# A change to a kernel

A Trainium2 kernel in raw Bass. Each change is traced through the code before it is run; then its result is given, and at the end why.

## The reference

~~~python
import numpy as np
import jax
import jax.numpy as jnp
def _softmax(x, axis=-1):
    return jax.nn.softmax(x, axis=axis)
def _gelu(x):
    return jax.nn.gelu(x, approximate=True)
def _silu(x):
    return jax.nn.silu(x)
def _sigmoid(x):
    return jax.nn.sigmoid(x)
def _layernorm(x, axis=-1, eps=1e-05):
    m = jnp.mean(x, axis=axis, keepdims=True)
    v = jnp.var(x, axis=axis, keepdims=True)
    return (x - m) / jnp.sqrt(v + eps)
def _scatter_add(tgt, idx, src, axis=0):
    return tgt.at[idx].add(src)
def _segment_sum(src, seg, n):
    return jax.ops.segment_sum(src, seg, n)
kernel_name = 'mk_adj_resnorm_d1_adj_r2_cd0312'
def setup_inputs(seed: int=0):
    np.random.seed(seed)
    _w = jnp.asarray
    def _rec_inputs():
        import jax
        import jax.numpy as jnp
        _gk = jax.random.key(seed)
        x = -0.000929 + 1 * jax.random.normal(jax.random.fold_in(_gk, 1), (2048, 256), jnp.float32)
        _a = jax.random.bernoulli(jax.random.fold_in(_gk, 2), 0.00390625, (2048, 2048))
        _af = _a.astype(jnp.float32)
        _af = _af * jax.random.uniform(jax.random.fold_in(_gk, 3), (2048, 2048), jnp.float32, 0.05, 5.22011)
        adj = _af
        return (x, adj)
    x, adj = _rec_inputs()
    def _L0_gnn_setup():
        import jax, jax.numpy as jnp
        import numpy as np
        N = 1024
        HID = 256
        H = 8
        key = jax.random.key(seed)
        ks = jax.random.split(key, 8)
        x = jax.random.normal(ks[0], (N, HID), dtype=jnp.float32)
        sp = jax.random.normal(ks[1], (N, N), dtype=jnp.float32)
        zero_mask = jax.random.uniform(ks[2], (N, N)) < 0.2
        spatial_encoding = jnp.where(zero_mask, 0.0, sp)
        edge_encoding = jax.random.normal(ks[3], (N, N), dtype=jnp.float32)
        s = 1.0 / np.sqrt(HID)
        Wq = jax.random.normal(ks[4], (HID, HID * H), dtype=jnp.float32) * s
        Wk = jax.random.normal(ks[5], (HID, HID * H), dtype=jnp.float32) * s
        Wv = jax.random.normal(ks[6], (HID, HID * H), dtype=jnp.float32) * s
        Wout = jax.random.normal(ks[7], (HID * H, HID), dtype=jnp.float32) * (1.0 / np.sqrt(HID * H))
        return {'x': x, 'spatial_encoding': spatial_encoding, 'edge_encoding': edge_encoding, 'Wq': Wq, 'Wk': Wk, 'Wv': Wv, 'Wout': Wout}
    _L0_gnn_all = _L0_gnn_setup()
    _L0_gnn_in = {k: v for k, v in _L0_gnn_all.items() if k in ('Wq', 'Wk', 'Wv', 'Wout')}
    del _L0_gnn_all
    return {'x': x, 'adj': adj, 'L0_gnn_Wq': _L0_gnn_in['Wq'], 'L0_gnn_Wk': _L0_gnn_in['Wk'], 'L0_gnn_Wv': _L0_gnn_in['Wv'], 'L0_gnn_Wout': _L0_gnn_in['Wout']}
def reference(x, adj, L0_gnn_Wq, L0_gnn_Wk, L0_gnn_Wv, L0_gnn_Wout):
    import jax
    import jax.numpy as jnp
    def _L0_gnn_ref(x, spatial_encoding, edge_encoding, Wq, Wk, Wv, Wout):
        import jax, jax.numpy as jnp
        import numpy as np
        N = 1024
        HID = 256
        H = 8
        n, d = x.shape
        h = Wq.shape[1] // d
        scale = d ** (-0.5)
        q = (x @ Wq).reshape(h, n, d)
        k = (x @ Wk).reshape(h, n, d)
        v = (x @ Wv).reshape(h, n, d)
        a = jnp.einsum('hnd,hmd->hnm', q, k) * scale
        a = a + spatial_encoding + edge_encoding
        mask = spatial_encoding == 0.0
        a = jnp.where(mask, -1000000.0, a)
        a = jax.nn.softmax(a, axis=-1)
        a = jnp.where(mask, 0.0, a)
        out = jnp.einsum('hnm,hmd->hnd', a, v)
        out = out.transpose(1, 0, 2).reshape(n, h * d)
        return out @ Wout
    x = _layernorm(x + _L0_gnn_ref(x, adj, adj, L0_gnn_Wq, L0_gnn_Wk, L0_gnn_Wv, L0_gnn_Wout), axis=-1)
    return x
_drawn_inputs = setup_inputs
def setup_inputs(seed=0):
    import zlib
    import numpy as np
    out = dict(_drawn_inputs(seed))
    spreads = {}
    factors = {}
    for name, (base, spread) in spreads.items():
        noise = np.random.default_rng([zlib.crc32(name.encode()), seed]).standard_normal(out[name].shape)
        drawn = base * np.exp(spread * noise) if base else spread * noise
        out[name] = jnp.asarray(drawn.astype(out[name].dtype))
    for name, factor in factors.items():
        out[name] = (out[name] * factor).astype(out[name].dtype)
    return out
~~~

## The kernel

This version passes the check below. Parts that the changes do not touch are left out, as marked.

~~~python
from contextlib import ExitStack
import concourse.bass as bass
from concourse import mybir
F32 = mybir.dt.float32
F32R = mybir.dt.float32r
U8 = mybir.dt.uint8
ALU = mybir.AluOpType
ACT = mybir.ActivationFunctionType
AX_X = mybir.AxisListType.X
P = 128
BANK = 512
HI, LO = 0, 1
BIG = 2.0 ** 100
FLOOR = -1.0e6
NO_FLOOR = -(2.0 ** 120)
LOWEST = -3.0e38
EPS = 1e-5
QUAD, QUADS = 32, 4
LAG = 3
RING = 6
SLOTS = 5
LO_EVERY = 2
def graph_attention_layernorm(nc, x, adj, wq, wk, wv, wout, out):
    N, D = x.shape
    H = wq.shape[1] // D
    C = N // (N // H)
    R = N // H
    KC = D // P
    HALVES = R // P
    TILES = C * HALVES
    BANKS = N // BANK
    TPB = BANK // P
    CHUNKS = N // P
    ALL = H * TILES
    SCALE = float(D) ** -0.5
    assert C == H and KC == 2 and HALVES == 2 and BANKS == 4 and BANK == KC * R and TILES == 16
    with ExitStack() as ctx:
        def sem(name):
            return ctx.enter_context(nc.semaphore(name))
        def sbuf(name, shape, dt=F32, where=ctx):
            return where.enter_context(nc.sbuf_tensor(name, shape, dt))
        m_dram = nc.dram_tensor("m_dram", [TILES, P, N], F32, kind="Internal").ap()
        y_acc = sbuf("y_acc", [P, TILES, D])
        ident = sbuf("ident", [P, P])
        k_split = sbuf("k_split", [P, 2, KC, N], F32R)
        v_split = sbuf("v_split", [P, CHUNKS, 2, D], F32R)
        q_split = [sbuf(f"q_split{i}", [P, 2, KC, R], F32R) for i in range(2)]
        vt_split = [sbuf(f"vt_split{i}", [P, 2, KC, R], F32R) for i in range(2)]
        before = ExitStack()
        raw_places = []
        for i in range(SLOTS + 1):
            sbuf(f"high_place{i}", [P, KC, D], where=before)
            raw_places.append(sbuf(f"raw_w{i}", [P, KC, D], where=before))
        sbuf("high_place_x", [P, HALVES, D], where=before)
        raw_x = sbuf("raw_x", [P, HALVES, D], where=before)
        raw_slot, raw_wout = raw_places[:SLOTS], raw_places[SLOTS]
        before.close()
        w_slot = [sbuf(f"w_slot{i}", [P, 2, KC, D], F32R) for i in range(SLOTS)]
        w_out = sbuf("w_out", [P, 2, KC, D], F32R)
        x_t = sbuf("x_t", [P, 2, KC, R], F32R)
        m_sb = [sbuf(f"m_sb{i}", [P, N]) for i in range(2)]
        t_p = sbuf("t_p", [P, N])
        blocks = [sbuf(f"blocks{i}", [P, N]) for i in range(2)]
        p_turned = sbuf("p_turned", [P, N])
        p_split = [sbuf(f"p_split{i}", [P, 2, N], F32R) for i in range(2)]
        ONE_PLACE = TILES - 2
        adj_place = [blocks[1][:, i * BANK:(i + 1) * BANK] for i in range(BANKS)]
        def turned_place(tau):
            return blocks[(tau - ONE_PLACE + 1) % 2 if tau >= ONE_PLACE else 0]
        def turned_before(tau):
            return tau - 1 if tau < ONE_PLACE else tau - 2 if tau > ONE_PLACE else None
        by_pool, by_dve = {}, {}
        for a in range(TILES * BANKS):
            t, q = divmod(a, BANKS)
            kind = by_pool if q in ((2,) if t == 0 else (1, 2, 3)) else by_dve
            kind[a] = len(kind) + 1
        def mark_before(a):
            earlier = [e for e in by_pool if e < a and e % BANKS % 2 == a % BANKS % 2]
            return max(earlier) if earlier else None
        zero_mark = [sbuf(f"zero_mark{i}", [P, BANK], U8) for i in range(3)]
        small = sbuf("small", [P, 180])
        taken = [0]
        def part_of_small(n):
            taken[0] += n
            return small[:, taken[0] - n:taken[0]]
        maxima = part_of_small(TILES * (BANKS + 1)).rearrange("p (t b) -> p t b", t=TILES)
        neg_max, row_sum, floor_exp, rdenom, count, no_mask = (part_of_small(TILES) for _ in range(6))
        chunk_count = part_of_small(BANKS)
        ln = sbuf("ln", [P, 144])
        bn = ln[:, 0:6]
        mean_var = ln[:, 8:8 + 2 * TILES].rearrange("p (t s) -> p t s", s=2)
        var_eps, std, rstd, newton, inv = (ln[:, 64 + i * TILES:64 + (i + 1) * TILES] for i in range(5))
        y_bank = [ctx.enter_context(nc.psum_tensor(f"y_bank{i}", [P, BANK], F32)) for i in range(2)]
        bank = [ctx.enter_context(nc.psum_tensor(f"bank{i}", [P, BANK], F32)) for i in range(RING)]
        ident_filled, ident_ready = sem("ident_filled"), sem("ident_ready")
        x_loaded = sem("x_loaded")
        w_loaded = [sem(f"w_loaded{i}") for i in range(SLOTS)]
        w_hi, w_lo = sem("w_hi"), sem("w_lo")
        wout_loaded, wout_hi, wout_lo = sem("wout_loaded"), sem("wout_hi"), sem("wout_lo")
        y_loaded = [sem(f"y_loaded{i}") for i in range(2)]
        projected, proj_hi = sem("projected"), sem("proj_hi")
        scores_done = sem("scores_done")
        emptied = [sem(f"emptied{i}") for i in range(RING)]
        max_ready, exp_done, floor_done = sem("max_ready"), sem("exp_done"), sem("floor_done")
        turned = sem("turned")
        shuffled = [sem(f"shuffled{i}") for i in range(QUADS)]
        p_hi, p_lo = sem("p_hi"), sem("p_lo")
        denom_ready, rdenom_ready = sem("denom_ready"), sem("rdenom_ready")
        y_done, y_half, y_added = sem("y_done"), sem("y_half"), sem("y_added")
        adj_loaded = [sem(f"adj_loaded{i}") for i in range(4)]
        marked, m_scaled, m_by_pool, m_by_dve = sem("marked"), sem("m_scaled"), sem("m_by_pool"), sem("m_by_dve")
        counted, floor_part, floors = sem("counted"), sem("floor_part"), sem("floors")
        m_stored = [sem(f"m_stored{i}") for i in range(2)]
        m_loaded = [sem(f"m_loaded{i}") for i in range(2)]
        bn_ready, mv_ready, ln_var, ln_std = sem("bn_ready"), sem("mv_ready"), sem("ln_var"), sem("ln_std")
        ln_step, normed, stored = sem("ln_step"), sem("normed"), sem("stored")
        adj_rows = adj.rearrange("(f p c) j -> c f p j", f=HALVES, c=C)
        x_pairs = x.rearrange("(f p c) e -> c p f e", f=HALVES, c=C)
        out_tokens = out.rearrange("(f p c) e -> f p c e", f=HALVES, c=C)
        y_tokens = y_acc[:].rearrange("p (c f) e -> p f c e", f=HALVES)
        TERMS = [(a, b, k) for k in range(KC) for a, b in ((HI, HI), (HI, LO), (LO, HI))]
        home, nth, fills = {}, {}, [0] * RING
        def give_home(key):
            r = len(home) % RING
            fills[r] += 1
            home[key] = (r, fills[r])
            if key[0] != "s":
                nth[key] = len(nth)
        w_order = {}
        def in_order(key):
            give_home(key)
            if key[0] in ("k", "q", "vt"):
                w_order[key] = len(w_order)
        LAST_Q = 2 * (C - 2)
        TURN_X = LAST_Q + 1
        FIRST_V = {(0, 3): (("vt", 0), ("vt", 1)), (1, 0): (("v", 0), ("vt", 2)), (1, 1): (("v", 1), ("vt", 3)),
                   (1, 2): (("v", 2), ("vt", 4)), (1, 3): (("v", 3), ("vt", 5)), (2, 0): (("v", 4), ("vt", 6)),
                   (2, 1): (("v", 5), ("vt", 7)), (2, 2): (("v", 6),), (2, 3): (("v", 7),)}
        LATER_V = {(1, 2): (("vt", 0),), (1, 3): (("vt", 1),), (2, 0): (("v", 0), ("vt", 2), ("v", 1), ("vt", 3)),
                   (2, 1): (("v", 2), ("vt", 4)), (2, 2): (("v", 3), ("vt", 5)), (2, 3): (("v", 4), ("vt", 6)),
                   (3, 0): (("v", 5), ("vt", 7)), (3, 1): (("v", 6), ("v", 7))}
        FIRST_K = {(0, 0): (4, 5), (0, 1): (6, 7)}
        NEXT_K = {(TILES - 1, 0): (0,), (TILES - 1, 1): (1, 2), (TILES - 1, 2): (3, 4), (TILES - 1, 3): (5, 6)}
        def due(tau, b):
            h, t = divmod(tau, TILES)
            if h >= H:
                return
            for c in FIRST_K.get((t, b), ()) if h == 0 else ((C - 1,) if (t, b) == (0, 0) else ()):
                yield "k", h, c
            if t % 2 == 0 and t <= LAST_Q and b == (2 if tau == 0 else 1):
                yield "q", h, t // 2 + 1
            for kind, c in (LATER_V if h else FIRST_V).get((t, b), ()):
                yield kind, h, c
            if h + 1 < H:
                if (t, b) == (TURN_X, 3):
# ... lines 156 to 160 left out
        def keys_due(tau):
            return tau % TILES == TILES - 1 and tau < ALL - 1
        START = (("k", 0, 0), ("k", 0, 1), ("q", 0, 0), ("k", 0, 2), ("k", 0, 3))
        in_order(("x", 0))
        for key in START:
            in_order(key)
        for tau in range(ALL):
# ... lines 168 to 172 left out
        W_FROM = {"k": wk, "q": wq, "vt": wv}
        LAST_TILES = ALL - 2
        EARLY_NORM = TILES - 4
        NORM_PARTS = [slice(0, EARLY_NORM), slice(EARLY_NORM, TILES - 2), slice(TILES - 2, TILES)]
        FIRST_NORM = slice(0, 3)
        def q_slot(h, c):
            return q_split[(h * C + c) % 2]
        def halves(bank_ap):
            return bank_ap[:].rearrange("p (o r) -> p o r", o=2)
        def place_of(key, part):
            kind, h = key[0], key[1]
            if kind == "x":
                return x_t[:, part]
            if kind == "k":
                return k_split[:, part, :, key[2] * R:(key[2] + 1) * R]
            if kind == "q":
                return q_slot(h, key[2])[:, part]
            if kind == "vt":
                return vt_split[key[2] % 2][:, part]
            return v_split[:, key[2] * HALVES:(key[2] + 1) * HALVES, part, :]
        def w_of(key):
            return w_slot[w_order[key] % SLOTS]
        def w_columns(n):
            kind, _, c = w_keys[n]
            return W_FROM[kind].rearrange("(k p) n -> p k n", p=P)[:, :, c * D:(c + 1) * D]
        def rows_of(w, h):
            return w[h * R:(h + 1) * R, :].rearrange("(a p) e -> p a e", p=P)
        def quad(i):
            return slice(i * QUAD, (i + 1) * QUAD)
        def m_piece(a):
            t, q = divmod(a, BANKS)
            rows = BANK // C
            return m_sb[t % 2][:].rearrange("p (c r) -> p c r", c=C)[:, :, q * rows:(q + 1) * rows]
        def moved_by_sync(tau):
            return QUADS - 1 if tau < ALL - 1 else QUADS // 2
        def by_chunk(ap):
            return ap.rearrange("p (j i b) -> p j i b", i=QUADS, b=QUAD)
        with nc.Block() as block:
            @block.sync
            def _(sp):
                def load_x(h):
                    if h:
                        sp.wait_ge(projected, nth["q", h - 1, C - 1] + 1)
                    sp.dma_start(raw_x[:], rows_of(x, h)).then_inc(x_loaded, 16)
                def load_w(n):
                    sp.dma_start(raw_slot[n % SLOTS][:], w_columns(n)).then_inc(w_loaded[n % SLOTS], 16)
                def load_wout(h):
                    if h:
                        sp.wait_ge(projected, nth["v", h - 1, C - 1] + 1)
                    sp.dma_start(raw_wout[:], rows_of(wout, h)).then_inc(wout_loaded, 16)
                def m_of(a):
                    if a in by_pool:
                        sp.wait_ge(m_by_pool, by_pool[a])
                    else:
                        sp.wait_ge(m_by_dve, by_dve[a])
                def load_adj(t, q):
                    if t >= TILES:
                        return
                    if t:
                        m_of((t - 1) * BANKS + q)
                    sp.dma_start(adj_place[q], adj_rows[t // 2, t % 2][:, q * BANK:(q + 1) * BANK]
                                 ).then_inc(adj_loaded[q], 16)
                def store_m(t):
                    for a in (t * BANKS, t * BANKS + 2, t * BANKS + 3):
                        m_of(a)
                    if t >= 2:
                        sp.wait_ge(m_stored[t % 2], 16 * (t // 2))
                    sp.dma_start(m_dram[t], m_sb[t % 2][:]).then_inc(m_stored[t % 2], 16)
                def load_y(c):
                    if c >= 2:
                        sp.wait_ge(y_loaded[c % 2], 16 * (c // 2))
                    sp.dma_start(y_acc[:, c * HALVES:(c + 1) * HALVES], x_pairs[c]).then_inc(y_loaded[c % 2], 16)
                def shuffle(tau, i):
                    if i == 0:
                        sp.wait_ge(turned, tau + 1)
                    if tau:
                        sp.wait_ge(p_lo, 4 * (tau - 1) + i + 1)
                    for j in range(moved_by_sync(tau)):
                        sp.dma_start(p_turned[quad(j), i * BANK:(i + 1) * BANK],
                                     turned_place(tau)[quad(i), j * BANK:(j + 1) * BANK]).then_inc(shuffled[i], 16)
                load_x(0)
                load_w(1)
# ... lines 255 to 281 left out
                def store_out(first, stop):
                    for f in range(HALVES):
                        sp.dma_start(out_tokens[f][:, first:stop], y_tokens[:, f, first:stop]).then_inc(stored, 16)
# ... lines 285 to 293 left out
            def _(pe):
                def own(key):
                    r, fill = home[key]
                    if fill > 1:
                        pe.wait_ge(emptied[r], fill - 1)
                    return bank[r]
                def wait_emptied(key):
                    r, fill = home[key]
                    pe.wait_ge(emptied[r], fill)
                def project(key, left, right):
                    dst = own(key)
                    for o in range(2):
                        for i, (a, b, k) in enumerate(TERMS):
                            mm = nc.tensor.matmul(dst[:, o * R:(o + 1) * R], left[:, a, k, o * P:(o + 1) * P],
                                                  right[:, b, k, :], start=(i == 0), stop=(i == len(TERMS) - 1))
                    mm.then_inc(projected, 1)
                def project_x(key):
                    wait_emptied(("x", key[1]))
                    pe.wait_ge(w_lo, w_order[key] + 1)
                    project(key, w_of(key), x_t)
                def project_v(key):
                    kind, h, c = key
                    pe.wait_ge(wout_lo, h + 1)
                    wait_emptied(("vt", h, c))
                    project(key, vt_split[c % 2], w_out)
                def turn_x(h):
                    dst = own(("x", h))
                    pe.wait_ge(x_loaded, 16 * (h + 1))
                    for kc in range(KC):
                        for f in range(HALVES):
                            mm = nc.tensor.transpose(dst[:, kc * R + f * P:kc * R + (f + 1) * P],
                                                     raw_x[:, f, kc * P:(kc + 1) * P], ident[:])
                    mm.then_inc(projected, 1)
                def scores(tau, b):
# ... lines 328 to 336 left out
                    for i, (a, kk, k) in enumerate(TERMS):
                        mm = nc.tensor.matmul(dst[:], q[:, a, k, f * P:(f + 1) * P],
                                              k_split[:, kk, k, b * BANK:(b + 1) * BANK],
                                              start=(i == 0), stop=(i == len(TERMS) - 1))
                    mm.then_inc(scores_done, 1)
                def values_hi(tau, g):
# ... lines 343 to 354 left out
                def values_lo(tau, first, last):
                    y = y_bank[tau % 2]
                    if first == 0:
                        pe.wait_ge(p_lo, 4 * (tau + 1))
                    for j in range(TPB * first, TPB * (last + 1)):
                        mm = nc.tensor.matmul(y[:, 0:D], p_split[tau % 2][:, LO, j * P:(j + 1) * P],
                                              v_split[:, j, HI], start=False, stop=(j == CHUNKS - 1))
                    if last == BANKS - 1:
                        mm.then_inc(y_done, 1)
                def values(tau, g):
                    values_hi(tau, g)
                    if tau % TILES == TILES - 1 and tau < ALL - 1:
                        values_lo(tau, g, g)
                    elif g % LO_EVERY == LO_EVERY - 1:
                        values_lo(tau, g + 1 - LO_EVERY, g)
# ... lines 370 to 373 left out
                for tau in range(ALL + LAG):
                    for g in range(BANKS):
# ... lines 376 to 379 left out
                        for key in due(tau, g):
                            if key[0] == "x":
                                turn_x(key[1])
                            elif key[0] == "v":
                                project_v(key)
                            else:
                                project_x(key)
                    if LAST_TILES <= tau < ALL:
                        for g in range(BANKS):
                            values(tau - LAG, g)
            @block.gpsimd
            def _(pool):
                nc.gpsimd.memset(t_p[:, 0:P], 1.0).then_inc(ident_filled, 1)
                pool.wait_ge(ident_filled, 1)
                nc.gpsimd.affine_select(out=ident[:], in_=t_p[:, 0:P], compare_op=ALU.is_equal, fill=0.0, base=0,
                                        pattern=[[-1, P]], channel_multiplier=1).then_inc(ident_ready, 1)
                split = [0]
                def lo_w(upto):
                    while split[0] < min(upto, len(w_keys)):
                        n = split[0]
                        split[0] = n + 1
                        w = w_slot[n % SLOTS]
                        pool.wait_ge(w_hi, n + 1)
                        nc.gpsimd.tensor_tensor(w[:, LO], raw_slot[n % SLOTS][:], w[:, HI].bitcast(F32),
                                                ALU.subtract).then_inc(w_lo, 1)
                def lo_wout(h):
                    pool.wait_ge(wout_hi, h + 1)
                    nc.gpsimd.tensor_tensor(w_out[:, LO], raw_wout[:], w_out[:, HI].bitcast(F32),
                                            ALU.subtract).then_inc(wout_lo, 1)
                def lo_p(tau, i):
                    hi, lo = (by_chunk(p_split[tau % 2][:, part])[:, :, i, :] for part in (HI, LO))
                    pool.wait_ge(p_hi, 4 * tau + i + 1)
                    nc.gpsimd.tensor_tensor(lo, p_turned[:, i * BANK:(i + 1) * BANK].rearrange(
                        "p (j b) -> p j b", b=QUAD), hi.bitcast(F32), ALU.subtract).then_inc(p_lo, 1)
                def add_adj(t, q):
                    a = t * BANKS + q
                    pool.wait_ge(m_scaled, by_pool[a])
                    nc.gpsimd.tensor_tensor(m_piece(a), m_piece(a), adj_place[q].rearrange("p (r c) -> p c r", c=C),
                                            ALU.add).then_inc(m_by_pool, 1)
                lo_w(3)
                for key in START:
                    lo_w(w_order[key] + 4)
                    if key == START[2]:
                        add_adj(0, 2)
                for tau in range(ALL + LAG):
                    t = tau % TILES
                    for b in range(BANKS):
                        if keys_due(tau) and b < 2:
                            for key in due(tau, b):
                                lo_w(w_order[key] + 3)
                        if 2 <= tau < ALL + 2 and b < 2:
                            lo_p(tau - 2, 2 * b)
                            if tau < ALL + 1:
                                lo_p(tau - 2, 2 * b + 1)
                        if tau + 1 < TILES and b:
                            add_adj(t + 1, b)
                        for key in due(tau, b):
                            if key in w_order:
                                lo_w(w_order[key] + 3)
                        if t == 0 and tau < ALL and b == (1 if tau == 0 else BANKS - 1):
                            lo_wout(tau // TILES)
            @block.scalar
            def _(act):
                split = [0]
                def hi_w(upto):
                    while split[0] < min(upto, len(w_keys)):
                        n = split[0]
                        split[0] = n + 1
                        w = w_slot[n % SLOTS]
                        act.wait_ge(w_loaded[n % SLOTS], 16 * (n // SLOTS + 1))
                        nc.scalar.activation(w[:, HI], raw_slot[n % SLOTS][:], ACT.Copy).then_inc(w_hi, 1)
                def load_w(n):
                    if n < len(w_keys):
                        if n >= SLOTS:
                            act.wait_ge(projected, nth[w_keys[n - SLOTS]] + 1)
                        act.dma_start(raw_slot[n % SLOTS][:], w_columns(n)).then_inc(w_loaded[n % SLOTS], 16)
                def hi_wout(h):
                    act.wait_ge(wout_loaded, 16 * (h + 1))
                    nc.scalar.activation(w_out[:, HI], raw_wout[:], ACT.Copy).then_inc(wout_hi, 1)
                def hi_of(key):
                    act.wait_ge(projected, nth[key] + 1)
                    nc.scalar.activation(place_of(key, HI), halves(bank[home[key][0]]), ACT.Copy,
                                         scale=SCALE / 2 if key[0] == "q" else 1.0).then_inc(proj_hi, 1)
                def exp_tile(tau):
                    t = tau % TILES
                    act.wait_ge(max_ready, tau + 1)
                    nc.scalar.activation(t_p[:], t_p[:], ACT.Exp, bias=neg_max[:, t:t + 1], scale=1.0,
                                         accum_out=row_sum[:, t:t + 1]).then_inc(exp_done, 1)
                    nc.scalar.activation(floor_exp[:, t:t + 1], maxima[:, t, BANKS:BANKS + 1], ACT.Exp,
                                         bias=neg_max[:, t:t + 1], scale=1.0).then_inc(floor_done, 1)
                def hi_p(tau, i):
                    if i == 0 and tau >= 2:
                        act.wait_ge(y_done, tau - 1)
                    act.wait_ge(shuffled[i], 64 * (tau + 1))
                    nc.scalar.activation(by_chunk(p_split[tau % 2][:, HI])[:, :, i, :],
                                         p_turned[:, i * BANK:(i + 1) * BANK].rearrange("p (j b) -> p j b", b=QUAD),
                                         ACT.Copy).then_inc(p_hi, 1)
                def sqrt_of(part, tiles):
                    act.wait_ge(ln_var, part + 1)
                    nc.scalar.activation(std[:, tiles], var_eps[:, tiles], ACT.Sqrt).then_inc(ln_std, 1)
                def load_m(tau):
                    if tau < TILES + 2:
                        act.wait_ge(m_stored[tau % 2], 16 * TILES // 2)
                    act.dma_start(m_sb[tau % 2][:], m_dram[tau % TILES]).then_inc(m_loaded[tau % 2], 16)
                def scale_mark(t, q):
                    a = t * BANKS + q
                    if t >= 2:
                        act.wait_ge(m_stored[t % 2], 16 * (t // 2))
                        act.wait_ge(max_ready, t - 1)
                    act.wait_ge(marked, a + 1)
                    nc.scalar.activation(m_piece(a), zero_mark[q % 2][:].rearrange("p (r c) -> p c r", c=C), ACT.Copy,
                                         scale=-BIG).then_inc(m_scaled, 1)
                def shuffle(tau, i):
                    if i == 0:
                        act.wait_ge(turned, tau + 1)
                    if tau:
                        act.wait_ge(p_lo, 4 * (tau - 1) + i + 1)
                    for j in range(moved_by_sync(tau), QUADS):
                        act.dma_start(p_turned[quad(j), i * BANK:(i + 1) * BANK],
                                      turned_place(tau)[quad(i), j * BANK:(j + 1) * BANK]).then_inc(shuffled[i], 16)
                def projected_of(tau, b):
                    for key in due(tau, b):
                        hi_of(key)
                        if key in w_order:
                            load_w(w_order[key] + SLOTS)
                            hi_w(w_order[key] + 3)
                load_w(0)
                hi_w(1)
                hi_of(("x", 0))
                hi_w(3)
                for key in START:
                    hi_of(key)
                    load_w(w_order[key] + SLOTS)
                    hi_w(w_order[key] + 4)
                    if key == START[2]:
                        scale_mark(0, 2)
                for tau in range(ALL + LAG):
                    h, t = divmod(tau, TILES)
                    if 1 <= tau <= ALL:
                        exp_tile(tau - 1)
                    if TILES <= tau + 1 < ALL:
                        load_m(tau + 1)
                    for b in range(BANKS):
                        if keys_due(tau) and b < 2:
                            projected_of(tau, b)
                        if 2 <= tau < ALL + 2 and b < 2:
                            hi_p(tau - 2, 2 * b)
                            hi_p(tau - 2, 2 * b + 1)
                        if tau + 1 < TILES and b:
                            scale_mark(t + 1, b)
                        if not (keys_due(tau) and b < 2):
                            projected_of(tau, b)
                        if tau == ALL and b == 1:
                            sqrt_of(0, NORM_PARTS[0])
                        if 1 <= tau <= ALL and b == 2:
                            for i in range(QUADS):
                                shuffle(tau - 1, i)
                        if t == 0 and tau < ALL and b == (1 if tau == 0 else BANKS - 1):
                            hi_wout(h)
                sqrt_of(1, NORM_PARTS[1])
                sqrt_of(2, NORM_PARTS[2])
            @block.vector
            def _(dve):
                def lo_of(key):
                    r = home[key][0]
                    dve.wait_ge(proj_hi, nth[key] + 1)
                    hi = place_of(key, HI).bitcast(F32)
                    if key[0] == "q":
                        nc.vector.scalar_tensor_tensor(out=place_of(key, LO), in0=halves(bank[r]), scalar=SCALE / 2,
                                                       in1=hi, op0=ALU.mult, op1=ALU.subtract
                                                       ).then_inc(emptied[r], 1)
                    else:
                        nc.vector.tensor_tensor(place_of(key, LO), halves(bank[r]), hi, ALU.subtract
                                                ).then_inc(emptied[r], 1)
                def score(tau, b):
                    r, t = home["s", tau, b][0], tau % TILES
                    dve.wait_ge(scores_done, BANKS * tau + b + 1)
                    if b == 0 and tau >= TILES:
                        dve.wait_ge(m_loaded[tau % 2], 16 * (tau // 2 - TILES // 2 + 1))
                    if b == 0 and tau:
                        dve.wait_ge(turned, tau)
                    if tau < TILES and b == 0:
                        dve.wait_ge(m_by_pool, max(n for a, n in by_pool.items() if a // BANKS == tau))
                        dve.wait_ge(m_by_dve, max(n for a, n in by_dve.items() if a // BANKS == tau))
                    nc.vector.tensor_tensor_reduce(out=t_p[:, b * BANK:(b + 1) * BANK], in0=bank[r][:],
                                                   in1=m_sb[tau % 2][:, b * BANK:(b + 1) * BANK], scale=2.0,
                                                   scalar=LOWEST, op0=ALU.add, op1=ALU.max,
                                                   accum_out=maxima[:, t, b:b + 1]).then_inc(emptied[r], 1)
                def row_max(tau):
                    t = tau % TILES
                    for b in range(BANKS):
                        r, fill = home["s", tau, b]
                        dve.wait_ge(emptied[r], fill)
                    if tau < TILES:
                        dve.wait_ge(floors, tau + 1)
                    nc.vector.tensor_reduce(neg_max[:, t:t + 1], maxima[:, t], AX_X, ALU.max,
                                            negate=True).then_inc(max_ready, 1)
                def turn(tau):
                    if tau and turned_before(tau) is not None:
                        for i in range(QUADS):
                            dve.wait_ge(shuffled[i], 64 * (turned_before(tau) + 1))
                    elif tau:
                        dve.wait_ge(m_by_pool, len(by_pool))
                        dve.wait_ge(m_by_dve, len(by_dve))
                    dve.wait_ge(exp_done, tau + 1)
                    nc.vector.transpose(turned_place(tau)[:].rearrange("p (q j b) -> p j q b", q=QUADS, b=QUAD),
                                        t_p[:].rearrange("p (j q b) -> p j q b", q=QUADS, b=QUAD)
                                        ).then_inc(turned, 1)
                def denominator(tau):
                    t = tau % TILES
                    dve.wait_ge(floor_done, tau + 1)
                    nc.vector.tensor_scalar(row_sum[:, t:t + 1], floor_exp[:, t:t + 1], count[:, t:t + 1],
                                            row_sum[:, t:t + 1], ALU.mult, ALU.add).then_inc(denom_ready, 1)
                    dve.wait_ge(denom_ready, tau + 1)
                    nc.vector.reciprocal(rdenom[:, t:t + 1], row_sum[:, t:t + 1]).then_inc(rdenom_ready, 1)
                def add_y(tau):
                    t = tau % TILES
                    y = y_acc[:, t, :]
                    if tau < TILES and t % HALVES == 0:
                        dve.wait_ge(y_loaded[t // HALVES % 2], 16 * (t // HALVES // 2 + 1))
                    dve.wait_ge(rdenom_ready, tau + 1)
                    dve.wait_ge(y_done, tau + 1)
                    nc.vector.scalar_tensor_tensor(out=y, in0=y_bank[tau % 2][:, 0:D], scalar=rdenom[:, t:t + 1], in1=y,
                                                   op0=ALU.mult, op1=ALU.add).then_inc(y_half, 1)
                    dve.wait_ge(y_half, tau + 1)
                    nc.vector.scalar_tensor_tensor(out=y, in0=y_bank[tau % 2][:, D:2 * D], scalar=rdenom[:, t:t + 1],
                                                   in1=y, op0=ALU.mult, op1=ALU.add).then_inc(y_added, 1)
                def build(t, q):
                    a = t * BANKS + q
                    mark = zero_mark[q % 2 if a in by_pool else 2]
                    dve.wait_ge(adj_loaded[q], 16 * (t + 1))
                    if t:
                        dve.wait_ge(counted, t)
                    if a in by_pool and mark_before(a) is not None:
                        dve.wait_ge(m_scaled, by_pool[mark_before(a)])
                    if a in by_dve and by_dve[a] > 1:
                        dve.wait_ge(m_by_dve, by_dve[a] - 1)
                    nc.vector.tensor_scalar(mark[:], adj_place[q], 0.0, None, ALU.is_equal, ALU.add,
                                            accum_out=chunk_count[:, q:q + 1]).then_inc(marked, 1)
                    if a in by_dve:
                        if t >= 2:
                            dve.wait_ge(m_stored[t % 2], 16 * (t // 2))
                        dve.wait_ge(marked, a + 1)
                        nc.vector.scalar_tensor_tensor(
                            out=m_piece(a), in0=mark[:].rearrange("p (r c) -> p c r", c=C), scalar=-BIG,
                            in1=adj_place[q].rearrange("p (r c) -> p c r", c=C),
                            op0=ALU.mult, op1=ALU.add).then_inc(m_by_dve, 1)
                    if q == BANKS - 1:
                        dve.wait_ge(marked, a + 1)
                        nc.vector.tensor_reduce(count[:, t:t + 1], chunk_count, AX_X, ALU.add).then_inc(counted, 1)
                        dve.wait_ge(counted, t + 1)
                        nc.vector.tensor_scalar(no_mask[:, t:t + 1], count[:, t:t + 1], 0.0, NO_FLOOR,
                                                ALU.is_equal, ALU.mult).then_inc(floor_part, 1)
                        dve.wait_ge(floor_part, t + 1)
                        nc.vector.tensor_scalar(maxima[:, t, BANKS:BANKS + 1], no_mask[:, t:t + 1], FLOOR, None,
                                                ALU.add).then_inc(floors, 1)
                def moments(t):
                    dve.wait_ge(y_added, (H - 1) * TILES + t + 1)
                    if t:
                        dve.wait_ge(mv_ready, t)
                    nc.vector.bn_stats(bn, y_acc[:, t, :]).then_inc(bn_ready, 1)
                    dve.wait_ge(bn_ready, t + 1)
                    nc.vector.bn_aggr(mean_var[:, t, :], bn).then_inc(mv_ready, 1)
                def all_vars(part, tiles):
                    dve.wait_ge(mv_ready, tiles.stop)
                    nc.vector.tensor_scalar(var_eps[:, tiles], mean_var[:, tiles, 1], EPS, None,
                                            ALU.add).then_inc(ln_var, 1)
                def inverse_std(part, tiles):
                    dve.wait_ge(ln_std, part + 1)
                    nc.vector.reciprocal(rstd[:, tiles], std[:, tiles]).then_inc(ln_step, 1)
                    dve.wait_ge(ln_step, 5 * part + 1)
                    nc.vector.tensor_tensor(newton[:, tiles], rstd[:, tiles], rstd[:, tiles],
                                            ALU.mult).then_inc(ln_step, 1)
                    dve.wait_ge(ln_step, 5 * part + 2)
                    nc.vector.tensor_tensor(inv[:, tiles], newton[:, tiles], var_eps[:, tiles],
                                            ALU.mult).then_inc(ln_step, 1)
                    dve.wait_ge(ln_step, 5 * part + 3)
                    nc.vector.tensor_scalar(newton[:, tiles], inv[:, tiles], -0.5, 1.5, ALU.mult,
                                            ALU.add).then_inc(ln_step, 1)
                    dve.wait_ge(ln_step, 5 * part + 4)
                    nc.vector.tensor_tensor(inv[:, tiles], newton[:, tiles], rstd[:, tiles],
                                            ALU.mult).then_inc(ln_step, 1)
                    dve.wait_ge(ln_step, 5 * part + 5)
                def normalise(tiles):
                    for t in range(tiles.start, tiles.stop):
                        nc.vector.tensor_scalar(y_acc[:, t, :], y_acc[:, t, :], mean_var[:, t, 0:1], inv[:, t:t + 1],
                                                ALU.subtract, ALU.mult).then_inc(normed, 1)
                def lo_p(tau, i):
                    hi, lo = (by_chunk(p_split[tau % 2][:, part])[:, :, i, :] for part in (HI, LO))
                    dve.wait_ge(p_hi, 4 * tau + i + 1)
                    nc.vector.tensor_tensor(lo, p_turned[:, i * BANK:(i + 1) * BANK].rearrange(
                        "p (j b) -> p j b", b=QUAD), hi.bitcast(F32), ALU.subtract).then_inc(p_lo, 1)
                lo_of(("x", 0))
                for q in range(BANKS):
# ... lines 674 to 715 left out
_INS = ["x", "adj", "L0_gnn_Wq", "L0_gnn_Wk", "L0_gnn_Wv", "L0_gnn_Wout"]
def kernel(**inputs):
# ... lines 718 to 722 left out
    for name in _INS:
        a = _np.ascontiguousarray(inputs[name])
        arrays[f"in_{name}_dram"] = a
        args.append(nc.dram_tensor(f"in_{name}_dram", a.shape, mybir.dt.from_np(a.dtype), kind="ExternalInput").ap())
    args.append(nc.dram_tensor("out_0_dram", inputs["x"].shape, F32, kind="ExternalOutput").ap())
# ... lines 728 to 731 left out
~~~

## The check

Each version is built for the chip and then run in the instruction-level simulator with its race detector on. The run must end, and the outputs must be finite and agree with the reference within bounds. A version can fail by a data race, a semaphore race, a deadlock, NaN or inf, wrong values, a read of memory that it has not written, or a refusal by the build. The simulator fills memory that was never written with NaN and refuses most reads of bytes that still belong to an earlier tile. The race detector takes semaphore waits and drains, with what follows from them, as order. Queue order serves between TensorE's matmuls and transposes, except in the row-tile case below; on another engine it does not order a compute instruction's write after an earlier compute instruction's read, whatever the distance. It also counts as data races, when nothing orders them, two engines on one PSUM bank and 32-partition quadrant, reads included; two matmuls from different row tiles of one tiling mode into one bank and quadrant; and two Pool instructions in which different Q7 cores both read or both write the same 16 partitions, the cores being counted from each operand's start partition. A wait on an engine's compute instruction covers its earlier compute instructions. Most reads of SBUF or PSUM bytes last written under another tensor's name are refused, padding included.

## Change 1, to the kernel above

~~~diff
--- before.py
+++ after.py
@@ -4,6 +4,7 @@
 F32 = mybir.dt.float32
 F32R = mybir.dt.float32r
 U8 = mybir.dt.uint8
+I8 = mybir.dt.int8
 ALU = mybir.AluOpType
 ACT = mybir.ActivationFunctionType
 AX_X = mybir.AxisListType.X
@@ -69,16 +70,25 @@
             return blocks[(tau - ONE_PLACE + 1) % 2 if tau >= ONE_PLACE else 0]
         def turned_before(tau):
             return tau - 1 if tau < ONE_PLACE else tau - 2 if tau > ONE_PLACE else None
+        small = sbuf("small", [P, 180])
+        ACT_MARKS = (1, 2)
+        big_count = sbuf("big_count", [P, len(ACT_MARKS)])
+        def marked_by_act(a):
+            return a // BANKS > 0 and a % BANKS in ACT_MARKS
         by_pool, by_dve = {}, {}
         for a in range(TILES * BANKS):
             t, q = divmod(a, BANKS)
             kind = by_pool if q in ((2,) if t == 0 else (1, 2, 3)) else by_dve
             kind[a] = len(kind) + 1
+        nth_mark, nth_signed = {}, {}
+        for a in range(TILES * BANKS):
+            kind = nth_signed if marked_by_act(a) else nth_mark
+            kind[a] = len(kind) + 1
         def mark_before(a):
-            earlier = [e for e in by_pool if e < a and e % BANKS % 2 == a % BANKS % 2]
+            earlier = [e for e in by_pool if e < a and not marked_by_act(e) and e % BANKS % 2 == a % BANKS % 2]
             return max(earlier) if earlier else None
         zero_mark = [sbuf(f"zero_mark{i}", [P, BANK], U8) for i in range(3)]
-        small = sbuf("small", [P, 180])
+        signs = sbuf("signs", [P, BANK], I8)
         taken = [0]
         def part_of_small(n):
             taken[0] += n
@@ -86,6 +96,7 @@
         maxima = part_of_small(TILES * (BANKS + 1)).rearrange("p (t b) -> p t b", t=TILES)
         neg_max, row_sum, floor_exp, rdenom, count, no_mask = (part_of_small(TILES) for _ in range(6))
         chunk_count = part_of_small(BANKS)
+        big = sbuf("big", [P, 1])
         ln = sbuf("ln", [P, 144])
         bn = ln[:, 0:6]
         mean_var = ln[:, 8:8 + 2 * TILES].rearrange("p (t s) -> p t s", s=2)
@@ -108,6 +119,8 @@
         denom_ready, rdenom_ready = sem("denom_ready"), sem("rdenom_ready")
         y_done, y_half, y_added = sem("y_done"), sem("y_half"), sem("y_added")
         adj_loaded = [sem(f"adj_loaded{i}") for i in range(4)]
+        big_filled = sem("big_filled")
+        signed, unscaled = sem("signed"), sem("unscaled")
         marked, m_scaled, m_by_pool, m_by_dve = sem("marked"), sem("m_scaled"), sem("m_by_pool"), sem("m_by_dve")
         counted, floor_part, floors = sem("counted"), sem("floor_part"), sem("floors")
         m_stored = [sem(f"m_stored{i}") for i in range(2)]
@@ -389,6 +402,7 @@
                             values(tau - LAG, g)
             @block.gpsimd
             def _(pool):
+                nc.gpsimd.memset(big[:], BIG).then_inc(big_filled, 1)
                 nc.gpsimd.memset(t_p[:, 0:P], 1.0).then_inc(ident_filled, 1)
                 pool.wait_ge(ident_filled, 1)
                 nc.gpsimd.affine_select(out=ident[:], in_=t_p[:, 0:P], compare_op=ALU.is_equal, fill=0.0, base=0,
@@ -414,8 +428,11 @@
                 def add_adj(t, q):
                     a = t * BANKS + q
                     pool.wait_ge(m_scaled, by_pool[a])
-                    nc.gpsimd.tensor_tensor(m_piece(a), m_piece(a), adj_place[q].rearrange("p (r c) -> p c r", c=C),
-                                            ALU.add).then_inc(m_by_pool, 1)
+                    adj_piece = adj_place[q].rearrange("p (r c) -> p c r", c=C)
+                    if marked_by_act(a):
+                        nc.gpsimd.tensor_tensor(m_piece(a), adj_piece, m_piece(a), ALU.subtract).then_inc(m_by_pool, 1)
+                    else:
+                        nc.gpsimd.tensor_tensor(m_piece(a), m_piece(a), adj_piece, ALU.add).then_inc(m_by_pool, 1)
                 lo_w(3)
                 for key in START:
                     lo_w(w_order[key] + 4)
@@ -486,9 +503,24 @@
                     if t >= 2:
                         act.wait_ge(m_stored[t % 2], 16 * (t // 2))
                         act.wait_ge(max_ready, t - 1)
-                    act.wait_ge(marked, a + 1)
+                    act.wait_ge(marked, nth_mark[a])
                     nc.scalar.activation(m_piece(a), zero_mark[q % 2][:].rearrange("p (r c) -> p c r", c=C), ACT.Copy,
                                          scale=-BIG).then_inc(m_scaled, 1)
+                def mark_zeros(t, q):
+                    a = t * BANKS + q
+                    if t >= 2:
+                        act.wait_ge(m_stored[t % 2], 16 * (t // 2))
+                        act.wait_ge(max_ready, t - 1)
+                    act.wait_ge(adj_loaded[q], 16 * (t + 1))
+                    if nth_signed[a] > 1:
+                        act.wait_ge(m_scaled, by_pool[max(e for e in nth_signed if e < a)])
+                        act.wait_ge(counted, t)
+                    nc.scalar.activation(signs[:], adj_place[q], ACT.Sign).then_inc(signed, 1)
+                    act.wait_ge(signed, nth_signed[a])
+                    nc.scalar.activation(m_piece(a), signs[:].bitcast(U8).rearrange("p (r c) -> p c r", c=C), ACT.Relu,
+                                         scale=-BIG, bias=big[:],
+                                         accum_out=big_count[:, ACT_MARKS.index(q):ACT_MARKS.index(q) + 1]
+                                         ).then_inc(m_scaled, 1)
                 def shuffle(tau, i):
                     if i == 0:
                         act.wait_ge(turned, tau + 1)
@@ -503,6 +535,7 @@
                         if key in w_order:
                             load_w(w_order[key] + SLOTS)
                             hi_w(w_order[key] + 3)
+                act.wait_ge(big_filled, 1)
                 load_w(0)
                 hi_w(1)
                 hi_of(("x", 0))
@@ -525,7 +558,10 @@
                         if 2 <= tau < ALL + 2 and b < 2:
                             hi_p(tau - 2, 2 * b)
                             hi_p(tau - 2, 2 * b + 1)
-                        if tau + 1 < TILES and b:
+                        if tau + 1 < TILES and b == 1:
+                            for q in ACT_MARKS:
+                                mark_zeros(t + 1, q)
+                        if tau + 1 < TILES and b and b not in ACT_MARKS:
                             scale_mark(t + 1, b)
                         if not (keys_due(tau) and b < 2):
                             projected_of(tau, b)
@@ -604,8 +640,28 @@
                     dve.wait_ge(y_half, tau + 1)
                     nc.vector.scalar_tensor_tensor(out=y, in0=y_bank[tau % 2][:, D:2 * D], scalar=rdenom[:, t:t + 1],
                                                    in1=y, op0=ALU.mult, op1=ALU.add).then_inc(y_added, 1)
+                def sum_counts(t):
+                    dve.wait_ge(marked, max(n for e, n in nth_mark.items() if e // BANKS == t))
+                    nc.vector.tensor_reduce(count[:, t:t + 1], chunk_count, AX_X, ALU.add).then_inc(counted, 1)
+                    dve.wait_ge(counted, t + 1)
+                    nc.vector.tensor_scalar(no_mask[:, t:t + 1], count[:, t:t + 1], 0.0, NO_FLOOR,
+                                            ALU.is_equal, ALU.mult).then_inc(floor_part, 1)
+                    dve.wait_ge(floor_part, t + 1)
+                    nc.vector.tensor_scalar(maxima[:, t, BANKS:BANKS + 1], no_mask[:, t:t + 1], FLOOR, None,
+                                            ALU.add).then_inc(floors, 1)
                 def build(t, q):
                     a = t * BANKS + q
+                    if marked_by_act(a):
+                        if q == max(ACT_MARKS):
+                            dve.wait_ge(m_scaled, by_pool[a])
+                            if t:
+                                dve.wait_ge(counted, t)
+                            nc.vector.tensor_scalar(chunk_count[:, ACT_MARKS[0]:ACT_MARKS[-1] + 1], big_count[:],
+                                                    1.0 / BIG, None, ALU.mult).then_inc(unscaled, 1)
+                            dve.wait_ge(unscaled, t)
+                        if q == BANKS - 1:
+                            sum_counts(t)
+                        return
                     mark = zero_mark[q % 2 if a in by_pool else 2]
                     dve.wait_ge(adj_loaded[q], 16 * (t + 1))
                     if t:
@@ -619,20 +675,13 @@
                     if a in by_dve:
                         if t >= 2:
                             dve.wait_ge(m_stored[t % 2], 16 * (t // 2))
-                        dve.wait_ge(marked, a + 1)
+                        dve.wait_ge(marked, nth_mark[a])
                         nc.vector.scalar_tensor_tensor(
                             out=m_piece(a), in0=mark[:].rearrange("p (r c) -> p c r", c=C), scalar=-BIG,
                             in1=adj_place[q].rearrange("p (r c) -> p c r", c=C),
                             op0=ALU.mult, op1=ALU.add).then_inc(m_by_dve, 1)
                     if q == BANKS - 1:
-                        dve.wait_ge(marked, a + 1)
-                        nc.vector.tensor_reduce(count[:, t:t + 1], chunk_count, AX_X, ALU.add).then_inc(counted, 1)
-                        dve.wait_ge(counted, t + 1)
-                        nc.vector.tensor_scalar(no_mask[:, t:t + 1], count[:, t:t + 1], 0.0, NO_FLOOR,
-                                                ALU.is_equal, ALU.mult).then_inc(floor_part, 1)
-                        dve.wait_ge(floor_part, t + 1)
-                        nc.vector.tensor_scalar(maxima[:, t, BANKS:BANKS + 1], no_mask[:, t:t + 1], FLOOR, None,
-                                                ALU.add).then_inc(floors, 1)
+                        sum_counts(t)
                 def moments(t):
                     dve.wait_ge(y_added, (H - 1) * TILES + t + 1)
                     if t:
~~~

### Trace

1. The diff, hunk by hunk.
- `I8` alias.
- `small` is allocated earlier; new `big_count` [P,2] and `signs` [P,512] I8; `marked_by_act`, `nth_mark`, `nth_signed`; `mark_before` skips ACT pieces.
- `big` [P,1]; semaphores `big_filled`, `signed`, `unscaled`.
- Pool: memset of `big`; `add_adj` gets a subtract form.
- ACT: `scale_mark` waits `nth_mark[a]`; new `mark_zeros`; a wait on `big_filled`; at b == 1 both ACT pieces are made, and `scale_mark` remains for q = 3.
- DVE: `sum_counts` is split out; `build` handles q = 1, 2 for t > 0 by rescaling `big_count` into `chunk_count`.

2. Space, bytes per partition. y_acc 16384, ident 512, k_split 32768, v_split 32768, q_split 8192, vt_split 8192, w_slot/w_out/x_t 28672, m_sb 16384, t_p 8192, blocks 16384, p_turned 8192, p_split 32768 give 209408. zero_mark 1536, small 720 and ln 576 make 212240. The new tensors add 8 + 512 + 4 = 524, so 212764. The Trainium skill puts usable SBUF at about 208 KiB, so next to nothing remains. Rounding each tensor to 32 bytes gives 209408 + 736 + 32 + 1536 + 512 + 32 + 576 = 212832; rounding to 64 gives 212928. The 32-byte rounding fits, narrowly. The temporary `before` places (14 × 2048 = 28672) are exactly covered by w_slot, w_out and x_t, so none of the new names lands on raw weights.

3. Arithmetic. adj is 0 or a value from 0.05 up. Sign gives 0 or 1 as int8, and the same bits as U8 are 0 or 1 (a -1 would read as 255). Relu(-BIG·s + BIG) gives BIG at s = 0 and 0 at s = 1 (or 255). Pool then computes `adj_piece - m_piece`: -BIG at a zero, adj elsewhere. The old form, -BIG·mark + adj, gives the same. Is the operand order right? The call is `tensor_tensor(m_piece(a), adj_piece, m_piece(a), ALU.subtract)`, first minus second as in `lo_w`. Values agree.

4. Counts. `accum_out` sums at most 512 terms of 2^100, that is at most 2^109, exact in fp32. DVE multiplies by 2^-100, a normal number, and recovers an integer. Does the accumulator add onto the old `big_count`? `row_sum[:, t]` is reused by every head through the same accum form with no clear, so it overwrites. `count` is then right.

5. Operand legality. Sign and Relu are activation functions named by the Trainium skill; bias may be a [P,1] pointer and SBUF is readable and writable by ACT. An int8 output is one byte to SBUF, where no 4-byte rule applies as it does in PSUM. U8 input with a p c r view was already fed to ACT. `big[:]` is F32. Whether the builder takes an int8 activation output is not stated, but no printed rule refuses it. Pool operands are all SBUF.

6. `m_scaled` numbering. by_pool: a=2→1, 5→2, 6→3, 7→4, 9→5, 10→6, 11→7, and so on to 61→44, 62→45, 63→46. ACT increments: START `scale_mark(0,2)` 1; tau=0 b=1 `mark_zeros(1,1)` 2, `(1,2)` 3; b=3 `scale_mark(1,3)` 4. Middle, tau=7: (8,1), (8,2), (8,3) in order. Last, tau=14: 44, 45, 46. The order matches Pool's `add_adj` order b = 1, 2, 3.

7. `marked` numbering. nth_mark: a=0..3→1..4, 4→5, 7→6, 8→7, 11→8, up to 63→34. DVE increments `marked` only in the non-ACT path, in build order, and the former `marked, a + 1` waits already required that order. `scale_mark(1,3)` waits 6, the mark of a=7. `sum_counts(0)` waits 4, `sum_counts(1)` waits 6, `sum_counts(15)` waits 34. Equal.

8. `signs` reuse and same-engine order. Sign to Relu: `act.wait_ge(signed, nth_signed[a])`, 1 for a=5, 2 for a=6, 30 for a=62. The next Sign overwrites after `act.wait_ge(m_scaled, by_pool[max(e for e in nth_signed if e < a)])`, the prior Relu: for a=6 it is 2, for a=9 it is by_pool[6]=3. Both RAW and WAR on ACT are held by waits.

9. `big_count` from ACT to DVE. DVE waits `m_scaled >= by_pool[a]` at q = 2, which covers q = 1's earlier Relu. Can the next tile overwrite column 0 early? mark_zeros(2,1) waits `counted >= 2`, which follows the rescale of tile 1 on DVE. For t=1 nothing earlier was read. Within DVE, `unscaled >= t` (1..15, one increment per tile) precedes the reduce, and `counted >= t` precedes the rewrite of `chunk_count`. All columns have a writer: 0 and 3 by DVE marks, 1 and 2 by the rescale, all four by marks at t = 0.

10. `zero_mark` after the new `mark_before`. a=7 uses zero_mark[1]: no earlier odd non-ACT pool piece exists, and a=1 and a=3 used zero_mark[2], so None is sound. a=11 waits by_pool[7]=4, its reader. a=2 is the only user of zero_mark[0].

11. The adj slices. DVE no longer reads q = 1, 2 for t > 0; ACT waits `adj_loaded[q] >= 16 * (t + 1)`. Does Pool lose its order after the load? Its `m_scaled` wait follows ACT's, so it holds by transitivity. The next load waits for Pool's add, after Sign by the `signed`/`m_scaled` chain. Two loads never share `adj_loaded[q]` in flight, since load t waits for piece t-1. `turn(14)` writing blocks[1] waits `m_by_pool` 46, which covers the last Sign.

12. m_sb. mark_zeros keeps `m_stored` and `max_ready` waits for t ≥ 2; t = 0, 1 are first uses. Score and store wait for `m_by_pool` unchanged. `big` is filled by Pool first and ACT waits `big_filled` before all else.

13. Deadlock. New edges: ACT at b = 1 waits for `adj_loaded[2]` and `counted >= t`, and DVE at build(t,2) waits for ACT. At tau, ACT needs sum_counts of tile tau, reached before score(tau,0), since that score waits on tile tau's pieces, whose q = 3 mark is in the same build call. The load of (tau+1,2) needs Pool's add from iteration tau-1. hi_p(tau-2, 2..3) comes before the ACT marks of iteration tau, so Pool's lo_p of tile tau-2 does not depend on them. `(1,2)` at tau=0 waits counted 1, from build(0,3), which precedes score(0,0). SP's and DVE's loop bodies are left out; the formerly required wait of build(t,3) on ACT's q = 1 scaling already placed DVE behind ACT's b = 1. No cycle appears in printed lines.

14. Weighing. No race or wrong count was found. The riskiest new access is the rescale reading `big_count` and its overwrite by the next tile, closed by `dve.wait_ge(m_scaled, by_pool[a])` and `act.wait_ge(counted, t)`. What remains is the narrow SBUF margin, the int8 output, and the unseen SP order. The forecast is a pass.

Verdict before the run: it passes the check (chance of passing: 81 in 100).

### Result

The version passed the check.

## Why change 1 passed

A near version produced NaN or inf:

~~~text
NonfiniteError: dt.float32@blocks1_set+512:[[2048, 128], [1, 512]]_scaled_and_biased has 73 nonfinite elements, 0.11138916015625%
~~~

From that version to this one (the hunks that bear on the fault; 4 others are left out):

~~~diff
--- before.py
+++ after.py
@@ -14,5 +15,4 @@
 FLOOR = -1.0e6
 NO_FLOOR = -(2.0 ** 120)
-LEAST_NORMAL = 2.0 ** -126
 LOWEST = -3.0e38
 EPS = 1e-5
@@ -73,5 +73,5 @@
         small = sbuf("small", [P, 180])
         ACT_MARKS = (1, 2)
-        big_count = small[:, 176:176 + len(ACT_MARKS)]
+        big_count = sbuf("big_count", [P, len(ACT_MARKS)])
         def marked_by_act(a):
             return a // BANKS > 0 and a % BANKS in ACT_MARKS
@@ -89,5 +89,5 @@
             return max(earlier) if earlier else None
         zero_mark = [sbuf(f"zero_mark{i}", [P, BANK], U8) for i in range(3)]
-        nonzero = sbuf("nonzero", [P, BANK], U8)
+        signs = sbuf("signs", [P, BANK], I8)
         taken = [0]
         def part_of_small(n):
@@ -513,11 +513,10 @@
                         act.wait_ge(max_ready, t - 1)
                     act.wait_ge(adj_loaded[q], 16 * (t + 1))
-                    if nth_absolute[a] > 1:
-                        act.wait_ge(m_scaled, by_pool[max(e for e in nth_absolute if e < a)])
+                    if nth_signed[a] > 1:
+                        act.wait_ge(m_scaled, by_pool[max(e for e in nth_signed if e < a)])
                         act.wait_ge(counted, t)
-                    nc.scalar.activation(nonzero[:], adj_place[q], ACT.Abs, scale=1.0 / LEAST_NORMAL
-                                         ).then_inc(absolute, 1)
-                    act.wait_ge(absolute, nth_absolute[a])
-                    nc.scalar.activation(m_piece(a), nonzero[:].rearrange("p (r c) -> p c r", c=C), ACT.Relu,
+                    nc.scalar.activation(signs[:], adj_place[q], ACT.Sign).then_inc(signed, 1)
+                    act.wait_ge(signed, nth_signed[a])
+                    nc.scalar.activation(m_piece(a), signs[:].bitcast(U8).rearrange("p (r c) -> p c r", c=C), ACT.Relu,
                                          scale=-BIG, bias=big[:],
                                          accum_out=big_count[:, ACT_MARKS.index(q):ACT_MARKS.index(q) + 1]
~~~

The place most easily broken is the first ACT pass, which must turn any weight into a bounded flag. In the passing version `nc.scalar.activation(signs[:], adj_place[q], ACT.Sign)` uses no scale: an edge gives 1, a zero 0. The Relu then forms exactly BIG or 0.

The near version instead used `ACT.Abs, scale=1.0 / LEAST_NORMAL`, a factor of 2^126. `setup_inputs` draws weights up to 5.22011, and any weight of 4 or more becomes at least 2^128, beyond finite fp32. The Trainium skill's activation-table page says the affine step is an fp32 multiply-add done before the function.

The message names `blocks1_set+512` with `_scaled_and_biased`: offset 512 with 512 columns is `adj_place[1]`, the slice of q = 1. It counts 73 of 65536 elements. Chance gives about 60: 256 expected edges, of which 1.22011/5.17011 are 4 or more. The deciding rule, that a nonfinite scaled and biased value of an activation fails, comes from the check and the message.

The near version also laid `big_count` on `small[:, 176:176 + len(ACT_MARKS)]`, while `chunk_count` takes columns 176 to 179. That overlap was never reached as a failure, so its outcome is not run. The separate `big_count` tensor removes it. The near version's effect on a chip is not run.

The trace in hindsight. Step 3 decided it: Sign gives 0 or 1, read unchanged as U8, and Relu yields BIG or 0, so both Pool forms agree. It did not ask about overflow in the first ACT pass, but Sign without a scale leaves none. Step 9 did not ask about the other near hazard, but `big_count` stands apart from `chunk_count`.

The recounted totals hold: 212764 bytes with little left, `by_pool` ending at 46, `nth_mark` at 34, `nth_signed` at 30. The pass settles for the build and simulator that the tensors fit and the int8 output written by ACT. Step 13 rested partly on left-out lines of SP and DVE, and step 7 on the build order there.

To carry over. When a mask is made by an activation with a scale, multiply the largest input by that scale before the function is applied, and check it against the fp32 limit. Check also that a new slice of a shared tensor does not lie on columns another name already takes.
